# A crossbar DMA transpose from SBUF to SBUF added to the sync queue between the two layers, with its own tile and semaphore

A Trainium2 kernel in raw Bass, reviewed for correctness before it was run.

## The reference

~~~python
import numpy as np
import jax
import jax.numpy as jnp
def _softmax(x, axis=-1):
    return jax.nn.softmax(x, axis=axis)
def _gelu(x):
    return jax.nn.gelu(x, approximate=True)
def _silu(x):
    return jax.nn.silu(x)
def _sigmoid(x):
    return jax.nn.sigmoid(x)
def _layernorm(x, axis=-1, eps=1e-05):
    m = jnp.mean(x, axis=axis, keepdims=True)
    v = jnp.var(x, axis=axis, keepdims=True)
    return (x - m) / jnp.sqrt(v + eps)
def _scatter_add(tgt, idx, src, axis=0):
    return tgt.at[idx].add(src)
def _segment_sum(src, seg, n):
    return jax.ops.segment_sum(src, seg, n)
kernel_name = 'mk_adj_resnorm_d2_adj_r2_a21315'
def setup_inputs(seed: int=0):
    np.random.seed(seed)
    _w = jnp.asarray
    def _rec_inputs():
        import jax
        import jax.numpy as jnp
        _gk = jax.random.key(seed)
        x = -0.000929 + 1 * jax.random.normal(jax.random.fold_in(_gk, 1), (4096, 128), jnp.float32)
        _a = jax.random.bernoulli(jax.random.fold_in(_gk, 2), 0.000976562, (4096, 4096))
        _af = _a.astype(jnp.float32)
        adj = _af
        return (x, adj)
    x, adj = _rec_inputs()
    def _L0_gnn_setup():
        import jax, jax.numpy as jnp
        import numpy as np
        N, D = (4096, 128)
        EDGE_PROB = 0.005
        COS_EPS = 1e-08
        key = jax.random.key(seed)
        kx, ka = jax.random.split(key)
        x = jax.random.normal(kx, (N, D), dtype=jnp.float32)
        adj = (jax.random.uniform(ka, (N, N)) < EDGE_PROB).astype(jnp.float32)
        return {'t': jnp.float32(0.0), 'x': x, 'adj': adj, 'alpha': jnp.float32(0.5), 'beta': jnp.float32(1.0)}
    _L0_gnn_all = _L0_gnn_setup()
    _L0_gnn_in = {k: v for k, v in _L0_gnn_all.items() if k in ('t', 'alpha', 'beta')}
    del _L0_gnn_all
    def _L1_gnn_setup():
        import jax, jax.numpy as jnp
        import numpy as np
        N = 8192
        IN_DIM = 128
        OUT_DIM = 128
        key = jax.random.key(seed)
        k1, k2, k3 = jax.random.split(key, 3)
        X = jax.random.normal(k1, (N, IN_DIM), dtype=jnp.float32)
        adjm = jax.random.uniform(k2, (N, N), dtype=jnp.float32)
        stdv = float(np.sqrt(2.0 / (IN_DIM + OUT_DIM)))
        weights = jax.random.uniform(k3, (IN_DIM, OUT_DIM), dtype=jnp.float32, minval=-stdv, maxval=stdv)
        return {'X': X, 'adjm': adjm, 'weights': weights}
    _L1_gnn_all = _L1_gnn_setup()
    _L1_gnn_in = {k: v for k, v in _L1_gnn_all.items() if k in ('weights',)}
    del _L1_gnn_all
    return {'x': x, 'adj': adj, 'L0_gnn_t': _L0_gnn_in['t'], 'L0_gnn_alpha': _L0_gnn_in['alpha'], 'L0_gnn_beta': _L0_gnn_in['beta'], 'L1_gnn_weights': _L1_gnn_in['weights']}
def reference(x, adj, L0_gnn_t, L0_gnn_alpha, L0_gnn_beta, L1_gnn_weights):
    import jax
    import jax.numpy as jnp
    def _L0_gnn_ref(t, x, adj, alpha, beta):
        import jax, jax.numpy as jnp
        import numpy as np
        N, D = (4096, 128)
        EDGE_PROB = 0.005
        COS_EPS = 1e-08
        deg = jnp.clip(adj.sum(axis=1), 1.0)
        dis = deg ** (-0.5)
        adj_norm = dis[:, None] * adj * dis[None, :]
        diffusion = adj_norm @ x - x
        norms = jnp.maximum(jnp.linalg.norm(x, axis=-1), COS_EPS)
        sim = x @ x.T / (norms[:, None] * norms[None, :])
        attn = jax.nn.softmax(beta * sim * adj, axis=1)
        attn = jax.lax.stop_gradient(attn)
        return diffusion + jax.nn.sigmoid(alpha) * (attn @ x - x)
    def _L1_gnn_ref(X, adjm, weights):
        import jax, jax.numpy as jnp
        import numpy as np
        N = 8192
        IN_DIM = 128
        OUT_DIM = 128
        XW = jnp.matmul(X, weights)
        Y = jnp.matmul(adjm, XW)
        return jax.nn.relu(Y)
    x = _layernorm(x + _L0_gnn_ref(L0_gnn_t, x, adj, L0_gnn_alpha, L0_gnn_beta), axis=-1)
    x = _layernorm(x + _L1_gnn_ref(x, adj, L1_gnn_weights), axis=-1)
    return x
_drawn_inputs = setup_inputs
def setup_inputs(seed=0):
    import zlib
    import numpy as np
    out = dict(_drawn_inputs(seed))
    spreads = {}
    factors = {}
    for name, (base, spread) in spreads.items():
        noise = np.random.default_rng([zlib.crc32(name.encode()), seed]).standard_normal(out[name].shape)
        drawn = base * np.exp(spread * noise) if base else spread * noise
        out[name] = jnp.asarray(drawn.astype(out[name].dtype))
    for name, factor in factors.items():
        out[name] = (out[name] * factor).astype(out[name].dtype)
    return out
~~~

## The kernel before

This version passed the check below.

Parts that the change does not touch are left out, as marked.

~~~python
from contextlib import ExitStack
import concourse.bass as bass
from concourse import mybir
ALU = mybir.AluOpType
ACT = mybir.ActivationFunctionType
AX = mybir.AxisListType
F32 = mybir.dt.float32
F16 = mybir.dt.float16
F8 = mybir.dt.float8e4
U8 = mybir.dt.uint8
U32 = mybir.dt.uint32
I32 = mybir.dt.int32
P = 128
K = 4
BANK = 512
BYTE_ONE = 64
BYTE_F8 = 2.0
XN_SCALE = 64.0
E_SCALE = 4096.0
X_SCALE = 4096.0
W_SCALE = 128.0
LN_EPS = 1e-5
MIN_NORM = 1e-8
LOWEST = -3.0e38
def two_layer_gnn(nc, x, adj, alpha, beta, weights, out):
    N, D = x.shape
    R = N // P
    B = R // K
    CH = 1024
    C = N // CH
    TC = CH // P
    H = N // BANK
    TH = BANK // P
    LAG = 3
    G = 4
    assert D == P and C == 4 and H == 8 and R == 32 and B == 8
    with ExitStack() as ctx:
        def sb(name, shape, dt):
            return ctx.enter_context(nc.sbuf_tensor(name, shape, dt))
        def psum(name, shape, dt):
            return ctx.enter_context(nc.psum_tensor(name, shape, dt))
        def sem(name):
            return ctx.enter_context(nc.semaphore(name))
        adjT = sb("adjT", [P, R, B, P], U32)
        land = sb("land", [P, 2, CH], F32)
        adj_bytes = sb("adj_bytes", [P, 2, N], U8)
        x_parts = sb("x_parts", [P, R, 2 * D], F16)
        xn_parts = sb("xn_parts", [P, 2, N], F16)
        xn_signed = sb("xn_signed", [P, 2, 2, P], F16)
        scores = sb("scores", [P, N], F32)
        u = sb("u", [P, R, D], F32)
        eT_parts = sb("eT_parts", [P, 4, 2, BANK], F16)
        ident = sb("ident", [P, P], F32)
        col = sb("col", [P, 29], F32)
        packed = sb("packed", [P, CH // K], U32)
        norm = sb("norm", [P, R], F32)
        norm_r = sb("norm_r", [P, R], F32)
        deg = sb("deg", [P, C, R], F32)
        dis = sb("dis", [P, R], F32)
        dis_out = sb("dis_out", [P, R], F32)
        cmax = sb("cmax", [P, H], F32)
        csum = sb("csum", [P, C], F32)
        stats = sb("stats", [P, 6], F32)
        mv = sb("mv", [P, 2, 2], F32)
        def c(n):
            return col[:, n:n + 1]
        alpha_c, beta_c, e_alpha, sigma, u_scale, abs_beta = (c(n) for n in range(6))
        neg_max, total, r_total, gain = (c(n) for n in range(6, 10))
        attn_scale, x_up, dif_scale, w_up, w_down, eps_c = (c(n) for n in range(10, 16))
        great = col[:, 16:18]
        pow2 = col[:, 18:20]
        rpow2 = col[:, 20:22]
        std = col[:, 22:24]
        sign_beta, top = c(24), c(25)
        table_loads = [c(26), c(27), c(28)]
        rstd = sb("rstd", [P, 2], F32)
        ps_s = psum("ps_s", [P, 2, BANK], F32)
        ps_e = psum("ps_e", [P, 4, BANK], F32)
        ps_acc = psum("ps_acc", [P, BANK], F32)
        ps_at = psum("ps_at", [P, BANK], F32)
        x_loaded = [sem(f"x_loaded{q}") for q in range(C)]
        small_loaded = sem("small_loaded")
        eps_set = sem("eps_set")
        w_loaded = sem("w_loaded")
        land_full = [sem("land_full0"), sem("land_full1")]
        x_again = [sem(f"x_again{q}") for q in range(C)]
        ident_zero = sem("ident_zero")
        ident_done = sem("ident_done")
        squares_done = sem("squares_done")
        norms2_done = sem("norms2_done")
        root_done = sem("root_done")
        dve_step = sem("dve_step")
        rnorm_done = sem("rnorm_done")
        xn_done = [sem(f"xn_done{q}") for q in range(C)]
        hi_scaled = sem("hi_scaled")
        xnt_turned = sem("xnt_turned")
        xnt_hi = sem("xnt_hi")
        xnt_lo = sem("xnt_lo")
        sign_done = sem("sign_done")
        signed = sem("signed")
        top_done = sem("top_done")
        great_done = sem("great_done")
        great_turned = sem("great_turned")
        great_diag = sem("great_diag")
        great_spread = sem("great_spread")
        scales_done = sem("scales_done")
        alpha_exp = sem("alpha_exp")
        sigma_done = sem("sigma_done")
        x_scaled = sem("x_scaled")
        x_hi = sem("x_hi")
        x_lo = sem("x_lo")
        u_init = sem("u_init")
        cast_done = sem("cast_done")
        pack_step = sem("pack_step")
        packed_done = sem("packed_done")
        adj_turned = sem("adj_turned")
        adj_stored = sem("adj_stored")
        s_done = sem("s_done")
        scores_done = sem("scores_done")
        max_done = sem("max_done")
        exp_done = sem("exp_done")
        e_turned = sem("e_turned")
        e_hi = sem("e_hi")
        e_lo = sem("e_lo")
        attn_part = sem("attn_part")
        u_half = sem("u_half")
        attn_read = sem("attn_read")
        total_done = sem("total_done")
        deg_done = sem("deg_done")
        deg_root = sem("deg_root")
        dis_done = sem("dis_done")
        y_done = sem("y_done")
        y_hi = sem("y_hi")
        y_lo = sem("y_lo")
        staged = sem("staged")
        rows_done = sem("rows_done")
        sums_read = sem("sums_read")
        hi_added = sem("hi_added")
        bn_done = sem("bn_done")
        var_done = sem("var_done")
        std_done = sem("std_done")
        rstd_done = sem("rstd_done")
        x1_done = sem("x1_done")
        x1_turned = sem("x1_turned")
        x1_kept = sem("x1_kept")
        out_done = sem("out_done")
        x1t_done = sem("x1t_done")
        xw_done = sem("xw_done")
        xw_hi = sem("xw_hi")
        xw_lo = sem("xw_lo")
        relu_done = sem("relu_done")
        out_stored = sem("out_stored")
        x_v = x.rearrange("(b p k) d -> p b (k d)", p=P, k=K)
        out_v = out.rearrange("(b p k) d -> b p (k d)", p=P, k=K)
        adj_v = adj.rearrange("(b p k) j -> b k p j", p=P, k=K)
        u_b = u[:, :, :].rearrange("p (b k) d -> p b (k d)", k=K)
        x_again_at = ([land[:, q, :].rearrange("p (r d) -> p r d", d=D) for q in range(2)]
                      + [adj_bytes[:, q, :].bitcast(F32).rearrange("p (r d) -> p r d", d=D) for q in range(2)])
        y_parts = xn_parts[:, :, :].rearrange("p a (r d) -> p r a d", d=D)
        x1t = scores[:, 0:2 * P].rearrange("p (a d) -> p a d", d=P)
        x1_now = scores[:, 2 * P:6 * P].rearrange("p (a d) -> p a d", d=P)
        wts = scores[:, 6 * P:7 * P]
        summed = scores[:, 7 * P:9 * P].rearrange("p (a d) -> p a d", d=P)
        xw_ps = [ps_acc, ps_at]
        wts_early = eT_parts[:, 0, 0, 0:2 * P].bitcast(F32)
        ones2 = eT_parts[0:2, 1, 1, 0:2 * P].bitcast(F32)
        mean = [mv[:, q, 0:1] for q in range(2)]
        var = [mv[:, q, 1:2] for q in range(2)]
        words = [adj_bytes[:, q, :].bitcast(U32).rearrange("p (i w) -> p i w", i=C) for q in range(2)]
        packed_f = packed[:, :].bitcast(F32)
        stage = [adj_bytes[:, q, :].bitcast(U32) for q in range(2)]
        stage8 = [adj_bytes[:, q, :].bitcast(F8).rearrange("p (b i k) -> p b i k", b=B, k=K) for q in range(2)]
        adjT8 = [adjT[:, r, :, :].rearrange("p b i -> p (b i)").bitcast(F8)
                 .rearrange("p (b i k) -> p b i k", b=B, k=K) for r in range(G)]
        adjT_rows = adjT[:, :, :, :].rearrange("p r b i -> p r (b i)")
        def score_bank(h, start):
            return ps_e[:, h - 2 if h < 4 else h - 4, :] if start and h % 4 >= 2 else ps_s[:, h % 2, :]
        block = ctx.enter_context(nc.Block())
        @block.sync
        def _(sp):
            sp.dma_start(u_b[:, 0:2, :], x_v[:, 0:2, :]).then_inc(x_loaded[0], 16)
            sp.dma_start(alpha_c, alpha.rearrange("(a o) -> a o", o=1).to_broadcast([P, 1])).then_inc(small_loaded, 16)
            sp.dma_start(beta_c, beta.rearrange("(a o) -> a o", o=1).to_broadcast([P, 1])).then_inc(small_loaded, 16)
            for q in range(1, C):
                sp.dma_start(u_b[:, 2 * q:2 * q + 2, :], x_v[:, 2 * q:2 * q + 2, :]).then_inc(x_loaded[q], 16)
            sp.dma_start(wts_early, weights).then_inc(w_loaded, 16)
            def land_piece(b, k, i):
                sp.dma_start(land[:, i % 2, :], adj_v[b, k, :, i * CH:(i + 1) * CH]).then_inc(land_full[i % 2], 16)
            for k in range(K):
                for i in range(C):
                    if k * C + i >= 2:
                        sp.wait_ge(cast_done, k * C + (i - 1))
                    land_piece(0, k, i)
            with sp.Fori(1, B) as b:
                for k in range(K):
                    for i in range(C):
                        sp.wait_ge(cast_done, b * (K * C) + (k * C + i - 1))
                        land_piece(b, k, i)
            for q in range(C):
                if q < 2:
                    sp.wait_ge(cast_done, C * R - 1 + q)
                else:
                    sp.wait_ge(scores_done, (R - 3 + q) * H)
                    sp.wait_ge(packed_done, R - 3 + q)
                sp.dma_start(x_again_at[q].rearrange("p (b k) d -> p b (k d)", b=2),
                             x_v[:, 2 * q:2 * q + 2, :]).then_inc(x_again[q], 16)
            sp.wait_ge(e_turned, R * H)
            sp.dma_start(wts, weights).then_inc(w_loaded, 16)
            with sp.Fori(0, B - 1) as b:
                sp.wait_ge(out_done, b * K + K)
                sp.dma_start(out_v[b], u_b[:, b, :]).then_inc(out_stored, 16)
            for part, r in ((slice(0, 3 * D), R - 1), (slice(3 * D, 4 * D), R)):
                sp.wait_ge(out_done, r)
                sp.dma_start(out_v[B - 1, :, part], u_b[:, B - 1, part]).then_inc(out_stored, 16)
            sp.wait_ge(out_stored, 16 * (B + 1))
        @block.gpsimd
        def _(pool):
            nc.gpsimd.memset(ones2, 1.0)
            nc.gpsimd.memset(ident[:, :], 0.0).then_inc(ident_zero, 1)
            pool.wait_ge(ident_zero, 1)
            nc.gpsimd.affine_select(out=ident[:, :], in_=ident[:, :], compare_op=ALU.not_equal, fill=1.0, base=0,
                                    pattern=[[-1, P]], channel_multiplier=1).then_inc(ident_done, 1)
            def unit_rows(q):
                pool.wait_ge(rnorm_done, q + 1)
                nc.gpsimd.tensor_tensor(
                    scores[:, q * CH:(q + 1) * CH].rearrange("p (r d) -> p r d", d=D), u[:, q * TC:(q + 1) * TC, :],
                    norm_r[:, q * TC:(q + 1) * TC].unsqueeze(2).to_broadcast([P, TC, D]),
                    ALU.mult).then_inc(xn_done[q], 1)
            def sign_block(r, q, first=False):
                if not first:
                    pool.wait_ge(s_done, r * H - H)
                nc.gpsimd.tensor_tensor(xn_signed[:, q, :, :], xn_parts[:, :, bass.ds(r * P, P)],
                                        sign_beta.unsqueeze(2).to_broadcast([P, 2, P]), ALU.mult).then_inc(signed, 1)
            def pack(r, q, first=False):
                pool.wait_ge(cast_done, r * C + C)
                if not first:
                    pool.wait_ge(adj_turned, r)
                nc.gpsimd.tensor_tensor(packed[:, :], words[q][:, 0, :], words[q][:, 1, :],
                                        ALU.add).then_inc(pack_step, 1)
                pool.wait_ge(pack_step, 2 * r + 1)
                nc.gpsimd.tensor_tensor(packed[:, :], packed[:, :], words[q][:, 2, :],
                                        ALU.add).then_inc(pack_step, 1)
                pool.wait_ge(pack_step, 2 * r + 2)
                nc.gpsimd.tensor_tensor(packed[:, :], packed[:, :], words[q][:, 3, :],
                                        ALU.add).then_inc(packed_done, 1)
            unit_rows(1)
            unit_rows(3)
            pool.wait_ge(sign_done, 1)
            pool.wait_ge(xnt_lo, 1)
            sign_block(0, 0, first=True)
            sign_block(1, 1, first=True)
            pool.wait_ge(scales_done, 1)
            for q in range(C):
                x_q, x_both = u[:, q * TC:(q + 1) * TC, :], x_parts[:, q * TC:(q + 1) * TC, :]
                pool.wait_ge(xn_done[q], 1)
                nc.gpsimd.tensor_scalar(x_q, x_q, x_up, 1.0, ALU.mult, ALU.mult).then_inc(x_scaled, 1)
                pool.wait_ge(x_scaled, q + 1)
                nc.gpsimd.tensor_scalar(x_both[:, :, 0:D], x_q, 1.0, 1.0, ALU.mult, ALU.mult).then_inc(x_hi, 1)
                pool.wait_ge(x_hi, q + 1)
                nc.gpsimd.tensor_tensor(x_both[:, :, D:2 * D], x_q, x_both[:, :, 0:D], ALU.subtract).then_inc(x_lo, 1)
                if q == 0:
                    pack(0, 0, first=True)
            sign_block(2, 0)
            pack(1, 1)
            pool.wait_ge(sigma_done, 1)
            for q in range(C):
                pool.wait_ge(x_lo, q + 1)
                v = u[:, q * TC:(q + 1) * TC, :].rearrange("p r d -> p (r d)")
                nc.gpsimd.tensor_scalar(v, v, u_scale, 1.0, ALU.mult, ALU.mult).then_inc(u_init, 1)
            with pool.Fori(2, R - 3, 2) as r:
                pack(r, 0)
                sign_block(r + 1, 1)
                pack(r + 1, 1)
                sign_block(r + 2, 0)
            pack(R - 2, 0)
            sign_block(R - 1, 1)
            pack(R - 1, 1)
            pool.wait_ge(dis_done, 1)
            for q in range(C):
                pool.wait_ge(x_again[q], 16)
                y_q = x_again_at[q]
                nc.gpsimd.tensor_tensor(y_q, y_q, norm_r[:, q * TC:(q + 1) * TC].unsqueeze(2).to_broadcast([P, TC, D]),
                                        ALU.mult).then_inc(y_done, 1)
                pool.wait_ge(y_done, q + 1)
                pool.wait_ge(s_done, (R - 1) * H + 2 * q + 2)
                nc.gpsimd.tensor_scalar(y_parts[:, q * TC:(q + 1) * TC, 0, :], y_q, 1.0, 1.0,
                                        ALU.mult, ALU.mult).then_inc(y_hi, 1)
        @block.scalar
        def _(act):
            def squares(q):
                act.wait_ge(x_loaded[q], 16)
                nc.scalar.activation(scores[:, q * CH:(q + 1) * CH],
                                     u[:, q * TC:(q + 1) * TC, :].rearrange("p r d -> p (r d)"),
                                     ACT.Square).then_inc(squares_done, 1)
            def block_squares(q):
                act.wait_ge(x_loaded[q], 16)
                for r in range(q * TC, (q + 1) * TC):
                    ins = nc.scalar.activation(scores[:, r * P:(r + 1) * P], u[:, r, :], ACT.Square,
                                               accum_out=norm[:, r:r + 1])
                ins.then_inc(squares_done, 1)
            def norm_root(q):
                act.wait_ge(norms2_done, q + 1)
                nc.scalar.activation(norm[:, q * TC:(q + 1) * TC], norm[:, q * TC:(q + 1) * TC], ACT.Sqrt,
                                     scale=1.0 / (XN_SCALE * XN_SCALE)).then_inc(root_done, 1)
            def cast(r, q, i, first=False):
                if not first:
                    act.wait_ge(packed_done, r - 1)
                act.wait_ge(land_full[i % 2], r * 32 + 16 * (i // 2 + 1))
                nc.scalar.activation(adj_bytes[:, q, i * CH:(i + 1) * CH], land[:, i % 2, :], ACT.Copy,
                                     scale=float(BYTE_ONE >> i), accum_out=deg[:, i, bass.ds(r, 1)]).then_inc(cast_done, 1)
            act.wait_ge(eps_set, 1)
            nc.scalar.activation(table_loads[0], eps_c, ACT.Sqrt)
            squares(0)
            squares(1)
            norm_root(0)
            squares(2)
            norm_root(1)
            block_squares(3)
            norm_root(2)
            cast(0, 0, 0, first=True)
            norm_root(3)
            for g in range(H):
                act.wait_ge(xnt_turned, g + 1)
                nc.scalar.activation(xn_parts[:, 0, g * BANK:(g + 1) * BANK], ps_e[:, g % 4, :],
                                     ACT.Copy).then_inc(xnt_hi, 1)
                if g % 2 == 1:
                    cast((g // 2 + 1) // C, (g // 2 + 1) // C, (g // 2 + 1) % C, first=True)
            act.wait_ge(small_loaded, 32)
            nc.scalar.activation(e_alpha, alpha_c, ACT.Exp, scale=-1.0).then_inc(alpha_exp, 1)
            act.wait_ge(scales_done, 1)
            cast(1, 1, 1, first=True)
            cast(1, 1, 2, first=True)
            def exps(r, i):
                if i == 0:
                    act.wait_ge(max_done, r + 1)
                nc.scalar.activation(scores[:, i * CH:(i + 1) * CH], scores[:, i * CH:(i + 1) * CH], ACT.Exp,
                                     bias=neg_max, scale=abs_beta, accum_out=csum[:, i:i + 1]).then_inc(exp_done, 1)
            def e_high(r, h, start):
                act.wait_ge(e_turned, r * H + (h + 1))
                if not (start and h < 4):
                    act.wait_ge(attn_part, r * H + (h - 3))
                nc.scalar.activation(eT_parts[:, h % 4, 0, :], ps_e[:, h % 4, :], ACT.Copy,
                                     scale=E_SCALE).then_inc(e_hi, 1)
            def row(r, q, start=False):
                casts = (4, 5, 6, 7) if start else (3, 4, 6, 7)
                exps(r, 0)
                exps(r, 1)
                for h in range(H):
                    if start and h == 2:
                        cast(1, 1, 3, first=True)
                    e_high(r, h, start)
                    if h == 1:
                        exps(r, 2)
                    if h == 2:
                        exps(r, 3)
                    if h in casts:
                        cast(r + 2, q, casts.index(h))
            def late_row(r, q):
                exps(r, 0)
                exps(r, 1)
                for h in range(H):
                    e_high(r, h, False)
                    if h == 1:
                        exps(r, 2)
                    if h == 2:
                        exps(r, 3)
                    if r == R - 2 and h == 3:
                        act.wait_ge(deg_done, 1)
                        nc.scalar.activation(dis[:, :], dis[:, :], ACT.Sqrt).then_inc(deg_root, 1)
                    if h == H - 2:
                        nc.scalar.activation(table_loads[1 + q], eps_c, ACT.Sqrt if q else ACT.Exp)
            row(0, 0, start=True)
            row(1, 1)
            with act.Fori(2, R - 3, 2) as r:
                row(r, 0)
                row(r + 1, 1)
            late_row(R - 2, 0)
            late_row(R - 1, 1)
            def root(r, q, base):
                act.wait_ge(var_done, r + (base + 1))
                nc.scalar.activation(std[:, q:q + 1], var[q], ACT.Sqrt, bias=eps_c).then_inc(std_done, 1)
            def turned_out(r, n):
                act.wait_ge(x1_done, r + 1)
                nc.scalar.activation(u[:, r, :], x1_now[:, n, :], ACT.Copy).then_inc(x1_kept, 1)
                act.wait_ge(x1_turned, r + 1)
                nc.scalar.activation(x1t[:, n % 2, :], ps_s[:, n % 2, 0:P], ACT.Copy).then_inc(x1t_done, 1)
            def xw_high(r, n):
                act.wait_ge(xw_done, r + 1)
                nc.scalar.activation(x_parts[:, r, 0:D], xw_ps[n % 2][:, 0:P], ACT.Copy,
                                     scale=w_up).then_inc(xw_hi, 1)
            def step(r, n, lag):
                if lag >= 5:
                    xw_high(r - 5, (n + 3) % G)
                if lag >= 4:
                    turned_out(r - 4, n)
                root(r, n % 2, 0)
            for r in range(2 * G):
                step(r, r % G, r)
            with act.Fori(2 * G, R - G + 1, G) as r:
                for n in range(G):
                    step(r + n, n, 5)
            for r in range(R - G, R):
                xw_high(r - 1, (r - 1) % G)
                turned_out(r, r % G)
            xw_high(R - 1, (R - 1) % G)
            def sum_high(r, n):
                act.wait_ge(rows_done, r + (R + 1))
                nc.scalar.activation(summed[:, n % 2, :], ps_e[:, n, 0:D], ACT.Copy, scale=w_down).then_inc(hi_scaled, 1)
# ... lines 409 to 418 left out
        def _(dve):
# ... lines 420 to 505 left out
            def e_low(r, h):
                dve.wait_ge(e_hi, r * H + (h + 1))
                nc.vector.scalar_tensor_tensor(eT_parts[:, h % 4, 1, :], ps_e[:, h % 4, :], E_SCALE,
                                               eT_parts[:, h % 4, 0, :], ALU.mult, ALU.subtract).then_inc(e_lo, 1)
            def attn_add(r):
                dve.wait_ge(attn_part, r * H + H)
# ... lines 512 to 672 left out
        def _(pe):
# ... lines 674 to 729 left out
            def attend(r, h, start=False):
# ... lines 731 to 735 left out
                for n in range(TH):
                    t = TH * h + n
                    nc.tensor.matmul(ps_acc[:, 0:2 * D], eT_parts[:, h % 4, 0, n * P:(n + 1) * P], x_parts[:, t, :],
                                     start=(t == 0), stop=(t == R - 1), skip_group_check=True)
                    ins = nc.tensor.matmul(ps_acc[:, 0:D], eT_parts[:, h % 4, 1, n * P:(n + 1) * P],
                                           x_parts[:, t, 0:D], start=False, stop=(t == R - 1), skip_group_check=True)
                ins.then_inc(attn_part, 1)
# ... lines 743 to 831 left out
_INS = ["x", "adj", "L0_gnn_alpha", "L0_gnn_beta", "L1_gnn_weights"]
def kernel(**inputs):
# ... lines 834 to 839 left out
    for name in _INS:
        a = _np.ascontiguousarray(inputs[name])
        arrays[f"in_{name}"] = a
        args.append(nc.dram_tensor(f"in_{name}", a.shape, _mybir.dt.from_np(a.dtype), kind="ExternalInput").ap())
    res = nc.dram_tensor("out_0", (4096, 128), _mybir.dt.float32, kind="ExternalOutput").ap()
# ... lines 845 to 848 left out
~~~

## The change

The change adds a 1 KiB-per-partition fp16 tile, `tpose`, and a semaphore, `tp_sem`. Once the last row's attention blocks have been turned, the sync engine transposes one hi-part slot of `eT_parts`, 128 by 512, into four 128 by 128 blocks with a DMA transpose. It waits for the full completion count of 16 before it reloads the weights and starts the output stores. The rest of the two-layer pipeline stays as it was.

~~~diff
--- before.py
+++ after.py
@@ -49,8 +49,10 @@
         xn_signed = sb("xn_signed", [P, 2, 2, P], F16)
         scores = sb("scores", [P, N], F32)
         u = sb("u", [P, R, D], F32)
         eT_parts = sb("eT_parts", [P, 4, 2, BANK], F16)
+        tpose = sb("tpose", [P, 4, P], F16)
+        tp_sem = sem("tp_sem")
         ident = sb("ident", [P, P], F32)
         col = sb("col", [P, 29], F32)
         packed = sb("packed", [P, CH // K], U32)
         norm = sb("norm", [P, R], F32)
@@ -204,8 +206,10 @@
                     sp.wait_ge(packed_done, R - 3 + q)
                 sp.dma_start(x_again_at[q].rearrange("p (b k) d -> p b (k d)", b=2),
                              x_v[:, 2 * q:2 * q + 2, :]).then_inc(x_again[q], 16)
             sp.wait_ge(e_turned, R * H)
+            sp.dma_start_transpose(tpose[:, :, :], eT_parts[:, 0, 0, :]).then_inc(tp_sem, 16)
+            sp.wait_ge(tp_sem, 16)
             sp.dma_start(wts, weights).then_inc(w_loaded, 16)
             with sp.Fori(0, B - 1) as b:
                 sp.wait_ge(out_done, b * K + K)
                 sp.dma_start(out_v[b], u_b[:, b, :]).then_inc(out_stored, 16)
~~~

## The check

The check is the build for the chip, then a run in the instruction-level simulator with its race detector on. The run must end, and the outputs must be finite and agree with the reference within bounds. The ways it can end:

A. it passes
B. a data race: two accesses to the same memory (SBUF, PSUM or DRAM) that nothing orders, a PSUM bank conflict among them
C. a semaphore race: a wait that different increments can meet, or an increment or clear that is not ordered with a wait and can change what the wait sees
D. deadlock or hang: instructions wait on each other for ever, whether the build finds the cycle, the simulator stops, or the run times out
E. NaN or inf turns up in an output or on the way
F. wrong values: finite, but they differ from the reference by more than the check allows
G. a read of memory that was never written or still holds another tile's data, or an access out of bounds
H. the build refuses the kernel: no space, an operand or instruction that the hardware rules do not allow, or a check of the builder such as low-precision accumulation
I. the chip stops the program with an error

## The review, before the run

**Source of the transpose, `eT_parts[:, 0, 0, :]`.** This slot is written by ACT in `e_high(r, h)` for `h % 4 == 0`, so twice per row, at h = 0 and h = 4. In the last row the second write is `e_high(31, 4)`. The new DMA reads the slot after `sp.wait_ge(e_turned, R * H)`, that is 256.

`e_turned` is PE's count of blocks turned into `ps_e`. It is the semaphore ACT waits on before it writes `eT_parts`: `act.wait_ge(e_turned, r * H + (h + 1))`. It therefore announces the input of `e_high`, not its output. The output is announced by `e_hi`, and `e_hi >= 253` would cover `e_high(31, 4)`. SP never waits on `e_hi`, `e_lo` or `attn_part`.

**Could 256 on `e_turned` imply that write indirectly?** The turn of block 7 goes to `ps_e[:, 3]`, which must first be freed by `e_high` and `e_low` of block 3. That gives `e_hi >= 252`, one short.

The PE loop is not shown. `LAG = 3` with four `ps_e` banks fits turn(h) followed by attend(h-3). In that order attend(4), the first PE instruction to need block 4's parts, comes after turn(7). Only an attend-first order would close the gap, and that order would leave one of the four banks without a purpose.

The other routes do not help. Turn(7) needs the last `exps(r, 3)`, which ACT issues after `e_high` 2 and before `e_high` 3. SP's earlier waits on `cast_done`, `scores_done` and `packed_done` all refer to earlier work. ACT's write for block 4 and the DMA's read of the same bytes are thus unordered. In time the write probably lands first, because ACT runs block 4 while DVE finishes `e_low` 3. That is luck, not an edge, and the race detector is on.

**Why the old use of this wait was sound.** The existing `sp.dma_start(wts, weights)` overwrites part of `scores`. The turns are the last readers of `scores` in layer one, so `e_turned` is right for it. It does not carry over to `eT_parts`.

**Space.** Per partition the old tensors take 131072 (`adjT`) + 8192 + 8192 + 5 × 16384 − 16384 + 1024 + 8192 + 512 and small ones, about 224980 bytes. With `tpose` it is about 226004 of 229376. This fits if no more than about 3.3 KB is reserved. A 4 KiB descriptor scratch would leave 225280 and the build would refuse. The weights are loaded twice and `ones2` lives inside `eT_parts`, which suggests tightness. The `nc` construction is not shown, so this stays open.

**Transpose rules.** By the Trainium skill's page "DMA: Bandwidth & Descriptors", a transpose must be issued from SP or ACT, with 2-byte data, a partition count that is a multiple of 16 and a 32-byte aligned SBUF destination. Here it is SP, fp16, 128 partitions, and `tpose` follows tensors that are all multiples of 1 KiB. The shape [128, 512] to [128, 4, 128] is consistent. No other transposing stream is visible in the shown code, so the two-stream corruption does not arise.

**Semaphore `tp_sem`.** One DMA adds 16 and one wait asks for 16, outside any loop. Safe.

**Hang.** SP only delays the second `w_loaded` and the output stores. The DMA depends on nothing later. Safe.

**Destination and values.** `tpose` is written once and read by nobody. Nothing in the shown code writes slot 0 after `e_high(31, 4)`, and PE's accesses to it are reads. The result is unaffected, so there is no numerical path to NaN or wrong output.

**Uninitialised reads.** The slot has been fully written many times by then. Safe.

**Least trust:** `sp.wait_ge(e_turned, R * H)` as guard for the read of `eT_parts[:, 0, 0, :]`.

Chances: A 0.14, B 0.48, C 0.01, D 0.02, E 0.01, F 0.01, G 0.02, H 0.30, I 0.01.

Forecast: B

## The result

The version failed with a data race.

~~~text
RaceCondition: Single-core race (core 0)
READ(eT_parts) without proper synchronization with prior op WRITE(eT_parts) which is Activation instruction #536, but this READ is only synchronized with Activation instructions through #535. The current op is SDMA packets on HWDGE queue of SP (qSPDynamicHW) engines 0,1,2,3,4,5,6,7,8,9,10,11,12,13,14,15 (#139 on engine 0).
Prior Instruction I-827 : ACT Activation wait:S[attn_part]>=249 out=[dt.float16@eT_parts_set:[[4096, 128], [1, 512]]] in=[dt.float32@ps_e_set:[[2048, 128], [1, 512]], 0, 4096, 0] func=ActivationFunctionType.Copy  update:S[e_hi]++1
Current Instruction I-235 :  SP DmaTransposeAnt wait:S[e_turned]>=256 out=[dt.float16@tpose_set:[[512, 128], [128, 4], [1, 128]]] in=[dt.float16@eT_parts_set:[[4096, 128], [1, 512]]] tile_src_rows=16 tile_src_cols=128  update:S[tp_sem]+=16
~~~

## The repair

A later version passed the same check. Against the failing version:

~~~diff
--- before.py
+++ after.py
@@ -201,18 +201,20 @@
             for q in range(C):
                 if q < 2:
                     sp.wait_ge(cast_done, C * R - 1 + q)
                 else:
                     sp.wait_ge(scores_done, (R - 3 + q) * H)
                     sp.wait_ge(packed_done, R - 3 + q)
                 sp.dma_start(x_again_at[q].rearrange("p (b k) d -> p b (k d)", b=2),
                              x_v[:, 2 * q:2 * q + 2, :]).then_inc(x_again[q], 16)
             sp.wait_ge(e_turned, R * H)
+            sp.wait_ge(e_hi, R * H)
+            sp.wait_ge(e_lo, R * H)
             sp.dma_start_transpose(tpose[:, :, :], eT_parts[:, 0, 0, :]).then_inc(tp_sem, 16)
             sp.wait_ge(tp_sem, 16)
             sp.dma_start(wts, weights).then_inc(w_loaded, 16)
             with sp.Fori(0, B - 1) as b:
                 sp.wait_ge(out_done, b * K + K)
                 sp.dma_start(out_v[b], u_b[:, b, :]).then_inc(out_stored, 16)
             for part, r in ((slice(0, 3 * D), R - 1), (slice(3 * D, 4 * D), R)):
                 sp.wait_ge(out_done, r)
                 sp.dma_start(out_v[B - 1, :, part], u_b[:, B - 1, part]).then_inc(out_stored, 16)
~~~

## Why

**The unordered pair.** ACT writes `eT_parts` in `e_high`:

`nc.scalar.activation(eT_parts[:, h % 4, 0, :], ps_e[:, h % 4, :], ACT.Copy, scale=E_SCALE).then_inc(e_hi, 1)`

The new DMA on the sync queue reads the slot for `h % 4 == 0`:

`sp.dma_start_transpose(tpose[:, :, :], eT_parts[:, 0, 0, :]).then_inc(tp_sem, 16)`

The wait directly before it is `sp.wait_ge(e_turned, R * H)`, the value 256 that the message prints.

**Which write it is.** The prior instruction waits on `attn_part` at 249. In `e_high` that value is `r * H + (h - 3)`, so `r * 8 + h` is 252. With h between 0 and 7 the only solution is r = 31, h = 4. This is the last write of slot 0 in the last row, and its increment is the 253rd of `e_hi`.

**Why 256 on `e_turned` does not cover it.** `e_turned` tells ACT that a block stands in `ps_e` and may be copied: `act.wait_ge(e_turned, r * H + (h + 1))`. It precedes `e_high` of the same block, so it cannot report that copy. The last turn, block 7, goes to `ps_e` bank 3, which block 3 held before. Freeing that bank needs `e_hi` at 252, and the write in question brings it to 253.

The message agrees: the read is ordered with Activation instructions through #535 and the write is #536. The PE lines that create the indirect edge are left out, so its exact route is inferred. The message does show that the edge ends just before the write: counted in the order of the shown scalar program, `e_high(31, 3)` is activation #535 and `e_high(31, 4)` is #536.

**The repair.** `sp.wait_ge(e_hi, R * H)` orders the write before the read. The increment is attached to the Activation itself, all 256 copies raise it, and SP issues the DMA only afterwards. This is a real ordering edge and does not merely silence the check. A wait for 253 should be enough for slot 0 (not run).

`sp.wait_ge(e_lo, R * H)` is not aimed at these bytes. `e_low` writes `eT_parts[:, h % 4, 1, :]`, while the DMA reads part 0. `e_low` does read part 0, but these two reads need no order.

The line does carry the needed order indirectly, because DVE runs `dve.wait_ge(e_hi, r * H + (h + 1))` before each increment of `e_lo`. As far as the shown code goes, either added line alone should therefore order this pair (the calls of `e_low` are left out, and neither line was run alone).

The older wait on `e_turned` remains right for `sp.dma_start(wts, weights)`, which overwrites part of `scores`. The wait on `tp_sem` and the shape of `tpose` have nothing to do with the fault, since the repaired version keeps both and passes.

**Not settled.** The message does not say whether the write had already landed when the DMA read. No shown line reads `tpose`, so its contents were not shown to be tested.

## On a chip

Nothing on the chip would order the two either: the Trainium skill's page "Trainium Architecture — The Big Picture" says the engines run in parallel and synchronize only through semaphores. A late ACT copy would leave older or mixed data in `tpose`, but no shown line reads `tpose`, so the output should not change. No chip run is shown.

## The review in hindsight

The review forecast B and named the pair that the tool reported. The deciding step was to ask what the semaphore announces: "It therefore announces the input of `e_high`, not its output." It then tested whether the order might follow indirectly, and found `e_hi >= 252` against the 253 needed. The message confirms that margin, with the edge reaching #535 and the write at #536.

The PE order, turn(h) followed by attend(h-3), was inferred from `LAG = 3` and four banks. The review said that the PE loop is not shown and that an attend-first order would close the gap; the message bears out that the gap is open.

The 0.30 on H came from the SBUF count of 226004 bytes with an unknown reserve. The run got as far as the race detector, so the build accepted the size, but the shown code could not have settled that beforehand. The remark that the write "probably lands first" is untested by any run, and the review rightly did not rest the forecast on it.

## What to carry to other kernels

When a new reader is placed behind an existing wait, check that the semaphore is raised by the writer of the bytes the reader touches. A count that releases a stage says its input is ready and does not by itself say that its output is written. Then follow the indirect edges with numbers: here bank reuse gave 252 and the last write of the slot was the 253rd. A wait that is right for the next instruction in the queue may protect a different buffer altogether.
